# A change to a kernel

A Trainium2 kernel in raw Bass. Each change is traced through the code before it is run; then its result is given, and at the end why.

## The inputs

From the reference program:

~~~python
kernel_name = 'mk_xattn_ffn_d4_seqx_r4_f92e62'
~~~

The reference program's inputs, by name, type and shape:

~~~text
x: float32 [4, 1024, 256]
ctx_1024: float32 [4, 77, 256]
mask_1x1xSxS2_ik0: int32 [1, 1, 1024, 77]
L0_xattn_Wq: float32 [256, 256]
L0_xattn_bq: float32 [256]
L0_xattn_Wk: float32 [256, 256]
L0_xattn_bk: float32 [256]
L0_xattn_Wv: float32 [256, 256]
L0_xattn_bv: float32 [256]
L0_xattn_Wo: float32 [256, 256]
L0_xattn_bo: float32 [256]
L0_ffn_signatures_raw: float32 [64, 256]
L0_ffn_knot_values: float32 [8]
L0_ffn_temperature: float32 [1]
L0_ffn_compress_w1: float32 [256, 64]
L0_ffn_compress_b1: float32 [64]
L0_ffn_compress_w2: float32 [64, 2]
L0_ffn_compress_b2: float32 [2]
L0_ffn_spline_w1: float32 [64, 2, 16]
L0_ffn_spline_b1: float32 [64, 16]
L0_ffn_spline_w2: float32 [64, 16, 1]
L0_ffn_spline_b2: float32 [64, 1]
L0_ffn_directions: float32 [64, 256]
L0_ffn_norm_gamma: float32 [256]
L0_ffn_norm_beta: float32 [256]
L0_ffn_output_scale: float32 [1]
L1_xattn_Wq: float32 [256, 256]
L1_xattn_bq: float32 [256]
L1_xattn_Wk: float32 [256, 16]
L1_xattn_bk: float32 [16]
L1_xattn_Wv: float32 [256, 16]
L1_xattn_bv: float32 [16]
L1_xattn_Wo: float32 [256, 256]
L1_xattn_bo: float32 [256]
L1_ffn_router: float32 [256, 8]
L1_ffn_experts_gate: float32 [8, 256, 128]
L1_ffn_experts_up: float32 [8, 256, 128]
L1_ffn_experts_down: float32 [8, 128, 256]
L1_ffn_shared_gate: float32 [256, 256]
L1_ffn_shared_up: float32 [256, 256]
L1_ffn_shared_down: float32 [256, 256]
L2_xattn_w1_w: float32 [256, 256]
L2_xattn_w1_b: float32 [256]
L2_xattn_w2_w: float32 [256, 512]
L2_xattn_w2_b: float32 [256]
L2_ffn_group_centroids: float32 [8, 256]
L2_ffn_expert_centroids: float32 [32, 256]
L2_ffn_bias: float32 [32]
L2_ffn_wg: float32 [32, 256, 512]
L2_ffn_wu: float32 [32, 256, 512]
L2_ffn_wd: float32 [32, 512, 256]
L2_ffn_sg: float32 [256, 512]
L2_ffn_su: float32 [256, 512]
L2_ffn_sd: float32 [512, 256]
L3_xattn_w_out: float32 [256, 256]
L3_xattn_b_out: float32 [256]
L3_ffn_w1: float32 [1024, 256]
L3_ffn_conv_w: float32 [1024, 1, 3]
L3_ffn_conv_b: float32 [1024]
L3_ffn_w2: float32 [256, 1024]
~~~

## The kernel

This version passes the check below. Parts that the changes do not touch are left out, as marked.

~~~python
import concourse.bass as bass
from concourse import mybir
from contextlib import ExitStack
import numpy as np
f32 = mybir.dt.float32
bf16 = mybir.dt.bfloat16
i32 = mybir.dt.int32
u32 = mybir.dt.uint32
f32r = mybir.dt.float32r
ALU = mybir.AluOpType
ACT = mybir.ActivationFunctionType
AX = mybir.AxisListType.X
P = 128
B, S, D = 4, 1024, 256
KC = D // P
CTX, CTXP = 77, 80
# ... lines 17 to 21 left out
TOK = TT * P
# ... lines 23 to 26 left out
E2, G2, K2, HE = 32, 8, 4, 512
CAP = int(B * S / E2 * K2 * 1.25)
CT = CAP // P
# ... lines 30 to 34 left out
NPR = LAG + 1
UNITS = KC * TT
FFN2 = HE // P
# ... lines 38 to 47 left out
class Sems:
    def __init__(self, nc, ctx):
        self.nc, self.ctx, self.all = nc, ctx, []
    def one(self, name):
        s = self.ctx.enter_context(self.nc.semaphore(name))
        self.all.append(s.num)
        return s
    def pair(self, name):
        return [self.one(f"{name}{g}") for g in range(G)]
    def rezero(self):
        for n in sorted(self.all):
            if n - 1 not in self.all:
                m = n
                while m + 1 in self.all:
                    m += 1
                self.nc.gpsimd.sem_clear(range(n, m + 1))
        self.nc.all_engine_barrier()
# ... lines 65 to 68 left out
def build(nc, a, out):
    top = ExitStack()
    with top:
# ... lines 72 to 76 left out
        def sbt(name, shape, dt=f32, ctx=top):
            return ctx.enter_context(nc.sbuf_tensor(name, shape, dt))
        GP = [top.enter_context(nc.psum_tensor(f"GP{g}", [P, 1024], f32)) for g in range(G)]
        SC = [top.enter_context(nc.psum_tensor(f"SC{g}", [P, 1024], f32)) for g in range(G)]
        ident = sbt("ident", [P, P])
# ... lines 82 to 90 left out
        both = ExitStack()
        with both:
            late_in, zero_in = both.enter_context(nc.semaphore("late_in")), both.enter_context(nc.semaphore("zero_in"))
            W = shared_buffers(sbt, both)
# ... lines 95 to 148 left out
def three_products(nc, out, lhs, rhs, start, stop):
    for n, (l, r) in enumerate(((0, 0), (0, 1), (1, 0))):
        last = nc.tensor.matmul(out, lhs[l], rhs[r], start=start and n == 0, stop=stop and n == 2)
    return last
# ... lines 153 to 193 left out
def attention_dve(nc, dve, T, sm, n, link, SC):
    for slot in range(UNITS + 1):
        for g in range(G):
            u = slot
            if u < UNITS:
                src, pr = four_heads(SC[g][:, :]), heads(T[f"PR{u % NPR}"][g][:, :, :])
# ... lines 200 to 241 left out
SPLIT_WEIGHTS = (("wg1", KC, E1 * DE), ("wu1", KC, E1 * DE), ("wd1", E1 + KC, D), ("wsg1", KC, D), ("wsu1", KC, D),
# ... lines 243 to 256 left out
    w["before"] = sb("before", [P, P], bf16)
    w["onesb"] = sb("onesb", [P, P], bf16)
    return w
def attention_layers(W, late_in, zero_in, xmid, nc, a, sbt, GP, SC, ident, identb, onesf, headof, blockhead, eps, x1, buf, oute, slots, gates, out):
    ctx = ExitStack()
    with ctx:
# ... lines 263 to 267 left out
        router1, route2, iota32, count, ctxT, before, onesb = (W[n] for n in ("router1", "route2", "iota32", "count", "ctxT", "before", "onesb"))
# ... lines 269 to 296 left out
        HG = two("HG", [P, TOK])
# ... lines 298 to 311 left out
        with pre:
# ... lines 313 to 321 left out
            block = pre.enter_context(nc.Block())
# ... lines 323 to 345 left out
            def _(sp):
                for n, (dst, src) in enumerate(loads):
                    full = dst[:, :, :] if len(dst.shape) == 3 else dst[:, :]
                    sp.dma_start(full, src).then_inc(loaded, 16)
                for dst, src in parts:
                    sp.dma_start(dst, src).then_inc(loaded, 16)
                sp.wait_ge(zeroed, 1)
                first = [(ctxT[:, :, 0:CTX], ctxTv[0])] + [(Xin[g][:, :, :], xv[0, g]) for g in range(G)]
                for dst, src in first:
                    sp.dma_start(dst, src).then_inc(first_in, 16)
                for dst, src in late_loads(a, W):
                    sp.dma_start(dst, src).then_inc(late_in, 16)
                for e in range(NZERO):
                    sp.dma_start(buf[e * P * ZR * ZREP:(e + 1) * P * ZR * ZREP, :].rearrange("(p z r) n -> p z (r n)", p=P, r=ZR),
                                 bc_at(zeros[:, :], 1, ZREP))\
                        .then_inc(zero_in, 16)
                sp.wait_ge(first_in, 16 * len(first))
# ... lines 363 to 423 left out
            def _(act):
                act.wait_ge(loaded, 16 * nload)
                nc.scalar.activation(csq[:, :], cen[:, :], ACT.Square, accum_out=cn[:, :]).then_inc(cached, 1)
                act.wait_ge(cached, 1)
                nc.scalar.activation(cn[:, :], cn[:, :], ACT.Sqrt).then_inc(rooted, 1)
            @block.tensor
            def _(pe):
                pe.wait_ge(made, 1)
                pe.wait_ge(quant, 1)
                for k in range(KC):
                    last = nc.tensor.transpose(GP[0][:, k * NT:(k + 1) * NT], sgs[:, k * P:(k + 1) * P], ident[0:NT, 0:NT])
                last.then_inc(tr, 1)
                pe.wait_ge(norm, 1)
                n = G2 + E2
                for k in range(KC):
                    last = nc.tensor.transpose(GP[1][:, k * n:(k + 1) * n], cen[:, k * P:(k + 1) * P], ident[0:n, 0:n])
                last.then_inc(tr, 1)
        sm.rezero()
        with nc.Fori(0, B) as b:
            rnd = ExitStack()
# ... lines 444 to 454 left out
                    def _(sp):
                        nextb = (b + 1) % B
                        sp.wait_ge(kv_psum, 2)
                        sp.dma_start(ctxT[:, :, 0:CTX], ctxTv[bass.ds(nextb, 1)].squeeze(0)).then_inc(ctx_in, 16)
                        for g in range(G):
                            sp.wait_ge(sm["x_bias"][g], 1)
                            sp.wait_ge(sm["xn_ready"][g], 1)
                            sp.dma_start(Xin[g][:, :, :], xv[bass.ds(nextb, 1), g].squeeze(0)).then_inc(sm["x_in"][g], 16)
                        for g in range(G):
                            sp.wait_ge(sm["x_done"][g], 1)
                            sp.dma_start(xmidv[bass.ds(b, 1), g].squeeze(0), T["X"][g][:, :, :]).then_inc(sm["x_out"][g], 16)
                        sp.wait_ge(ctx_in, 16)
                        for g in range(G):
                            sp.wait_ge(sm["x_in"][g], 16)
                            sp.wait_ge(sm["x_out"][g], 16)
                    @block.gpsimd
                    def _(pool):
                        def add_row(g, row, ready, need):
                            pool.wait_ge(ready[g], need)
                            x = T["X"][g][:, :, :]
                            nc.gpsimd.tensor_tensor(x, x, bc_at(row[:, :], 1, TT), ALU.add).then_inc(sm["x_bias"][g], 1)
                        for g in range(G):
                            nc.gpsimd.tensor_tensor(T["X"][g][:, :, :], Xin[g][:, :, :], bc_at(bo0r[:, :], 1, TT), ALU.add).then_inc(sm["x_bias"][g], 1)
                        attention_pool(nc, pool, T, sm, 0)
                        for g in range(G):
                            add_row(g, betar, sm["xn_ready"], 2)
                        for g in range(G):
                            add_row(g, bo1r, sm["xn_ready"], 3)
                        attention_pool(nc, pool, T, sm, 1)
# ... lines 484 to 769 left out
def feed_forward_layers(W, late_in, zero_in, xmid, nc, a, sbt, GP, SC, ident, identb, onesf, headof, blockhead, eps, x1, buf, oute, slots, gates, out):
    ctx = ExitStack()
    with ctx:
# ... lines 773 to 782 left out
        high, low = ({n: sb(f"{n}_{part}", [P, k, c], f32r) for n, k, c in SPLIT_WEIGHTS} for part in ("hi", "lo"))
# ... lines 784 to 786 left out
        HG, HF = two("HG", [P, TOK]), two("HF", [P, TOK])
        Xin = two("Xin", [P, TT, D])
        ctxN = sb("ctxN", [CTXP, D])
        w1_2, w2_2, router1, route2, b1_2c, b2_2r, bias2r, iota32, count, ctxT, before, onesb = (
            W[n] for n in ("w1_2", "w2_2", "router1", "route2", "b1_2c", "b2_2r", "bias2r", "iota32", "count", "ctxT", "before", "onesb"))
# ... lines 792 to 808 left out
        with pre:
# ... lines 810 to 813 left out
            with nc.Block() as block:
                @block.sync
                def _(sp):
                    sp.dma_start(ctxT[:, :, 0:CTX], ctxTv[0]).then_inc(first_in, 16)
                    sp.dma_start(ctxN[0:CTX, :], a["ctx"][0]).then_inc(first_in, 16)
                    for g in range(G):
                        sp.dma_start(Xin[g][:, :, :], xmidv[0, g]).then_inc(first_in, 16)
                    sp.wait_ge(first_in, 16 * (2 + G))
                @block.scalar
                def _(act):
                    act.wait_ge(late_in, 16 * nlate)
                    for n, _, _ in SPLIT_WEIGHTS:
                        nc.scalar.activation(high[n][:, :, :], W[n], ACT.Copy).then_inc(split_high, 1)
                def low_halves(engine, eng, mine):
                    for i, (n, _, _) in enumerate(SPLIT_WEIGHTS):
                        if (n in by_pool) == mine:
                            engine.wait_ge(split_high, i + 1)
                            eng.tensor_tensor(low[n][:, :, :], W[n], high[n][:, :, :].bitcast(f32), ALU.subtract).then_inc(split_low, 1)
                @block.vector
                def _(dve):
                    for g in range(G):
                        nc.vector.memset(T["PR0"][g][:, :, :], 0.0)
                        nc.vector.memset(coef[g][:, :, :], 1.0)
                    low_halves(dve, nc.vector, False)
                @block.gpsimd
                def _(pool):
                    low_halves(pool, nc.gpsimd, True)
            sm.rezero()
        scattered = [ctx.enter_context(nc.semaphore(f"scattered{g}")) for g in range(G)]
        with nc.Fori(0, B) as b:
            rnd = ExitStack()
            with rnd:
# ... lines 846 to 851 left out
                vchain, achain, ctx_in, stored = (sm_all.one("f_" + n) for n in ("vchain", "achain", "ctx_in", "stored"))
                with nc.Block() as block:
                    @block.sync
                    def _(sp):
                        nextb = (b + 1) % B
                        for g in range(G):
                            sp.wait_ge(sm["x_copied"][g], 1)
                            sp.wait_ge(sm["xn_ready"][g], 1)
                            sp.dma_start(Xin[g][:, :, :], xmidv[bass.ds(nextb, 1), g].squeeze(0)).then_inc(sm["x_in"][g], 16)
                        for g in range(G):
                            sp.wait_ge(sm["ot_psum"][g], 1)
                        sp.dma_start(ctxT[:, :, 0:CTX], ctxTv[bass.ds(nextb, 1)].squeeze(0)).then_inc(ctx_in, 16)
                        sp.dma_start(ctxN[0:CTX, :], a["ctx"][bass.ds(nextb, 1)].squeeze(0)).then_inc(ctx_in, 16)
                        for g in range(G):
                            sp.wait_ge(sm["slots_ready"][g], 1)
                            sp.dma_start(slots[bass.ds(b * G + g, 1)].squeeze(0), slot_out[g][:, :, :].rearrange("p t k -> p (t k)")).then_inc(stored, 16)
                            sp.dma_start(gates[bass.ds(b * G + g, 1)].squeeze(0), gk[g][:, :, :].rearrange("p t k -> p (t k)")).then_inc(stored, 16)
                            sp.wait_ge(sm["dn_taken"][g], E1 + KC + FFN2)
                            sp.dma_start(x1v[bass.ds(b, 1), g].squeeze(0), T["X"][g][:, :, :]).then_inc(sm["x_out"][g], 16)
                        sp.wait_ge(ctx_in, 32)
                        sp.wait_ge(stored, 16 * 2 * G)
                        for g in range(G):
                            sp.wait_ge(sm["x_in"][g], 16)
                            sp.wait_ge(sm["x_out"][g], 16)
                    @block.gpsimd
                    def _(pool):
# ... lines 878 to 886 left out
                        def low_hidden(q):
                            for g in range(G):
                                hi, lo = Hs[g][q % 2]
                                pool.wait_ge(sm["h_high"][g], q + 1)
                                nc.gpsimd.tensor_tensor(lo[:, :], HF[g][:, :], hi[:, :].bitcast(f32), ALU.subtract).then_inc(sm["h_low"][g], 1)
# ... lines 892 to 915 left out
                    def _(act):
# ... lines 917 to 940 left out
                        def split_xt():
                            for g in range(G):
                                act.wait_ge(sm["xt_ready"][g], nxt[g])
                                nc.scalar.activation(XTs[g][0][:, :, :], T["XT"][g][:, :, :], ACT.Copy).then_inc(sm["xt_high"][g], 1)
                        def gated_steps(base, count, between=None):
                            for e in range(count):
                                q = base + e
                                for g in range(G):
                                    act.wait_ge(sm["gu_psum"][g], q + 1)
                                    if q:
                                        act.wait_ge(sm["h_mult"][g], q)
                                    nc.scalar.activation(HG[g][:, :], SC[g][:, 0:TOK], ACT.Silu).then_inc(sm["silu_ready"][g], 1)
                                if e == 0 and between is not None:
                                    between()
                                for g in range(G):
                                    act.wait_ge(sm["h_mult"][g], q + 1)
                                    if q >= 2:
                                        act.wait_ge(sm["dn_psum"][g], q - 1)
                                    nc.scalar.activation(Hs[g][q % 2][0][:, :], HF[g][:, :], ACT.Copy).then_inc(sm["h_high"][g], 1)
# ... lines 960 to 971 left out
                        for g in range(G):
                            act.wait_ge(sm["pt_psum"][g], 1)
                            nc.scalar.activation(T["PT"][g][:, :], GP[g][0:CTXP, 0:TOK], ACT.Copy).then_inc(sm["pt_ready"][g], 1)
                        for g in range(G):
                            act.wait_ge(sm["ot_psum"][g], 1)
                            nc.scalar.activation(T["OT"][g][:, :, :].rearrange("p k n -> p (k n)"), GP[g][:, :], ACT.Copy).then_inc(sm["ot_ready"][g], 1)
# ... lines 978 to 990 left out
                    def _(pe):
# ... lines 992 to 1017 left out
                        def gated(base, count, nsplit, between, gate_w, up_w, down_w):
                            def down(e):
                                q = base + e
                                for g in range(G):
                                    pe.wait_ge(sm["h_low"][g], q + 1)
                                    if q:
                                        pe.wait_ge(sm["dn_taken"][g], q)
                                    for t in range(TT):
                                        last = three_products(nc, GP[g][:, t * D:(t + 1) * D], [h[:, t * P:(t + 1) * P] for h in Hs[g][q % 2]],
                                                              [down_w(w, e) for w in WS], True, True)
                                    last.then_inc(sm["dn_psum"][g], 1)
                            for e in range(count):
                                q = base + e
                                for g in range(G):
                                    if e == 0:
                                        pe.wait_ge(sm["xt_low"][g], nsplit)
                                    if q:
                                        pe.wait_ge(sm["h_mult"][g], q)
# ... lines 1036 to 1039 left out
                                    last.then_inc(sm["gu_psum"][g], 1)
# ... lines 1041 to 1111 left out
                    @block.vector
                    def _(dve):
# ... lines 1114 to 1128 left out
                        def take_down(base, count, weight, low, between=None):
# ... lines 1130 to 1132 left out
                            def take(e):
                                for g in range(G):
                                    dve.wait_ge(sm["dn_psum"][g], base + e + 1)
# ... lines 1136 to 1138 left out
                                    last.then_inc(sm["dn_taken"][g], 1)
                                    dve.wait_ge(sm["dn_taken"][g], base + e + 1)
                            for e in range(count):
                                q = base + e
                                for g in range(G):
# ... lines 1144 to 1146 left out
                                    tt(HF[g][:, :], HG[g][:, :], SC[g][:, TOK:2 * TOK], ALU.mult).then_inc(sm["h_mult"][g], 1)
                                if low:
                                    for g in range(G):
                                        hi, lo = Hs[g][q % 2]
                                        dve.wait_ge(sm["h_high"][g], q + 1)
                                        tt(lo[:, :], HF[g][:, :], hi[:, :].bitcast(f32), ALU.subtract).then_inc(sm["h_low"][g], 1)
# ... lines 1153 to 1161 left out
                        for g in range(G):
# ... lines 1163 to 1166 left out
                            tt(prob[g][:, :, :], prob[g][:, :, :], bc_last(m1[g][:, :], E1), ALU.subtract).then_inc(sm["sub_ready"][g], 1)
# ... lines 1168 to 1186 left out
                        for g in range(G):
                            dve.wait_ge(sm["scores_ready"][g], 1)
                            src = SC[g][:, 0:TT * CTXP].rearrange("p (t k) -> p t k", k=CTXP)[:, :, 0:CTX]
                            link(nc.vector.reduce_max(T["mx"][g][:, 0:TT], src, AX))
                            tt(T["PR0"][g][:, 0:TT, 0:CTX], src, bc_last(T["mx"][g][:, 0:TT], CTX), ALU.subtract).then_inc(sm["shifted"][g], 1)
# ... lines 1192 to 1196 left out
                        for g in range(G):
# ... lines 1198 to 1201 left out
                            n = G2 + E2
# ... lines 1203 to 1219 left out
                            for t in range(TT):
                                e4 = rsc[g][:, t, G2:].rearrange("p (g e) -> p g e", g=G2)
                                last = tt(e4, e4, bc_last(gm[g][:, t, :], E2 // G2), ALU.mult)
                            link(last)
                            for t in range(TT):
                                e4 = rsc[g][:, t, G2:].rearrange("p (g e) -> p g e", g=G2)
                                last = tt(e4, e4, bc_last(gmb[g][:, t, :], E2 // G2), ALU.add)
# ... lines 1227 to 1234 left out
                            for t in range(TT):
                                last = tt(oh4[g][:, t, :, :], bc_at(iota32[:, :], 1, K2), bc_last(idxf[g][:, t, 0:K2], E2), ALU.is_equal)
# ... lines 1237 to 1239 left out
                            tt(gk[g][:, :, :], top8[g][:, :, 0:K2], bc_last(top8[g][:, :, 0], K2), ALU.subtract).then_inc(sm["g_sub"][g], 1)
                        def places():
                            for g in range(G):
                                dve.wait_ge(sm["pos_psum"][g], 1)
                                last = tt(Mf[g][:, :, :], GP[g][:, 0:TT * E2].rearrange("p (t e) -> p t e", e=E2), bc_at(count[:, :], 1, TT), ALU.add)
                                if g == G - 1:
                                    link(last)
                                    last = tt(count[:, :], count[:, :], GP[g][:, TT * E2:(TT + 1) * E2], ALU.add)
                                last.then_inc(sm["pos_taken"][g], 1)
                                dve.wait_ge(sm["pos_taken"][g], 1)
                            for g in range(G):
                                for t in range(TT):
                                    last = tt(ohp[g][:, t, :, :], oh4[g][:, t, :, :], bc_at(Mf[g][:, t, :], 1, K2), ALU.mult)
                                link(last)
                                link(nc.vector.reduce_sum(pos[g][:, :, :], ohp[g][:, :, :, :], AX))
                                link(tsc(keep[g][:, :, :], pos[g][:, :, :], float(CAP), None, ALU.is_lt))
                                base = slot[g][:, :, :]
                                link(tsc(base, idxf[g][:, :, 0:K2], float(CAP), None, ALU.mult))
                                link(tt(place[g][:, :, :], base, pos[g][:, :, :], ALU.add))
                                link(tsc(far[g][:, :, :], keep[g][:, :, :], -1e6, 1e6, ALU.mult, ALU.add))
                                link(tt(place[g][:, :, :], place[g][:, :, :], far[g][:, :, :], ALU.add))
                                nc.vector.tensor_copy(slot_in[g][:, :, :], place[g][:, :, :]).then_inc(sm["places_ready"][g], 1)
                                link(tsc(pos[g][:, :, :], pos[g][:, :, :], float(CAP - 1), None, ALU.min))
                                link(tt(base, base, pos[g][:, :, :], ALU.add))
                                link(nc.vector.tensor_copy(slot_out[g][:, :, :], base))
                                dve.wait_ge(sm["g_exp"][g], 1)
                                link(nc.vector.reduce_sum(m1[g][:, :], gk[g][:, :, :], AX))
                                link(nc.vector.reciprocal(m1[g][:, :], m1[g][:, :]))
                                link(tt(gk[g][:, :, :], gk[g][:, :, :], bc_last(m1[g][:, :], K2), ALU.mult))
# ... lines 1269 to 1275 stand in the diff
    ctx = ExitStack()
    with ctx:
        def two(name, shape, dt=f32):
            return [sbt(f"{name}_{i}", shape, dt, ctx) for i in range(2)]
# ... lines 1280 to 1286 stand in the diff
        rowsin, rowsout = two("rowsin", [P, CT, D]), two("rowsout", [P, CT, D])
        gate_w = [[w[:, 0, :].rearrange("p (k n) -> p k n", k=KC) for w in Wsp[i]] for i in range(2)]
        up_w = [[w[:, 1, :].rearrange("p (k n) -> p k n", k=KC) for w in Wsp[i]] for i in range(2)]
        down_w = [[w[:, 2, :].rearrange("p (h n) -> p h n", h=FFN2) for w in Wsp[i]] for i in range(2)]
        NU = FFN2 * NCH
# ... lines 1292 to 1457 stand in the diff
    EARLY = 0
    PH = 3
    BT = G * TT
    with ctx:
        def sb(name, shape, dt=f32):
            return sbt(name, shape, dt, ctx)
        def two(name, shape, dt=f32):
            return [sb(f"{name}_{g}", shape, dt) for g in range(G)]
        T = {}
        for name, shape in (("X", [P, TT, D]), ("XN", [P, TT, D]), ("XT", [P, KC, TOK]), ("OT", [P, KC, TOK]),
                            *((f"PR{i}", [P, HH, CTXP]) for i in range(NPR)), ("PT", [P, 2, BLK, P]), ("stats", [P, TT, 6]),
                            ("mv", [P, TT, 2]), ("sd", [P, TT]), ("rstd", [P, TT]), ("nw", [P, TT]), ("mx", [P, HH]),
                            *((f"rs{i}", [P, HH]) for i in range(NPR))):
            T[name] = two("L3" + name, shape)
        wo3, bo3r = sb("wo3", [P, KC, D]), sb("bo3r", [P, D])
        w1q, w2q = sb("w1q", [P, KC, DHID], f32r), sb("w2q", [P, NHC, D], bf16)
# ... lines 1474 to 1499 left out
        gathered = [ctx.enter_context(nc.semaphore(f"gathered{g}")) for g in range(G)]
# ... lines 1501 to 1517 left out
        def gather(g, t, picks):
            for k in picks:
                nc.gpsimd.indirect_dma_start(picked[g][:, t, k, :], None, oute[:, :],
                                             bass.IndirectOffsetOnAxis(ap=so[g][:, t, k:k + 1], axis=0)).then_inc(gathered[g], 16)
        pre = ExitStack()
        with pre:
            sm = Sems(nc, pre)
            loaded, summed, vchain, total, padded, slots_in, first_in, mask_in, ctx_in = (
                sm.one("p3_" + n) for n in ("loaded", "summed", "vchain", "total", "padded", "slots_in", "first_in", "mask_in", "ctx_in"))
            w1f = SL[:, 0:KC, :]
            w2f = SL[:, KC:KC + 2, :].rearrange("p a b -> p (a b)").rearrange("p (k d) -> p k d", d=D)
            part = sbt("part", [P, 2], ctx=pre)
            ws = sbt("ws", [P, 2], ctx=pre)
            with nc.Block() as block:
                @block.sync
                def _(sp):
# ... lines 1534 to 1537 left out
                    for dst, src in loads:
                        sp.dma_start(dst, src).then_inc(loaded, 16)
# ... lines 1540 to 1542 left out
                    ctx = [(ctxT[:, :, 0:CTX], ctxTv[0])]
                    ctx += [(ctxrows[p0:p0 + n, j, :], a["ctx"][0, c0:c0 + n, :]) for j, p0, c0, n in pieces]
                    for dst, src in ctx:
                        sp.dma_start(dst, src).then_inc(ctx_in, 16)
# ... lines 1547 to 1549 left out
                    for dst, src in first:
                        sp.dma_start(dst, src).then_inc(first_in, 16)
                    sp.wait_ge(first_in, 16 * len(first))
                @block.gpsimd
                def _(pool):
                    pool.wait_ge(slots_in, 16 * G)
                    for g in range(G):
                        for t in range(TT):
                            gather(g, t, range(K2))
                    for g in range(G):
                        pool.wait_ge(gathered[g], 16 * TT * K2)
                @block.vector
                def _(dve):
# ... lines 1563 to 1577 left out
                    for i, wm in enumerate((wm1, wm2)):
                        link(nc.vector.tensor_scalar(wm[:, :], GP[0][:, i:i + 1], 1.0 / (D * DHID), 1e-5, ALU.mult, ALU.max))
                        link(nc.vector.reciprocal(ws[:, i:i + 1], wm[:, :]))
                    for i, (w, q) in enumerate(((w1f, w1q[:, :, :]), (w2f, w2q[:, :, :]))):
                        link(nc.vector.tensor_scalar(w, w, ws[:, i:i + 1], MAGIC, ALU.mult, ALU.add))
                        link(nc.vector.tensor_scalar(w, w, MAGIC, -1.0, ALU.subtract, ALU.max))
# ... lines 1584 to 1592 left out
                @block.tensor
                def _(pe):
                    pe.wait_ge(summed, 1)
                    nc.tensor.matmul(GP[0][:, 0:2], onesf[:, :], part[:, :], start=True, stop=True).then_inc(total, 1)
            sm.rezero()
        with nc.Fori(0, B) as b:
            rnd = ExitStack()
            with rnd:
                sa = Sems(nc, rnd)
                sm = {n: sa.pair("l3_" + n) for n in ATTENTION_SEMS + (
                    "x_in", "x_out", "gates_in", "slots_in", "var_ready", "sd_ready", "xn_ready", "xt_psum", "xt_ready", "y_psum", "x_bias",
                    "xq_ready", "xq_high", "xq_low", "h_psum", "z0_ready", "z_ready", "s_ready",
                    "am_ready", "amt_psum", "s2_psum", "o_psum", "o_ready")}
                vchain, pchain, ctx_in, s2_ready, amx, pooled, rounded, q_ready = (
                    sa.one("l3_" + n) for n in ("vchain", "pchain", "ctx_in", "s2_ready", "amx", "pooled", "rounded", "q_ready"))
                with nc.Block() as block:
                    @block.sync
                    def _(sp):
                        nextb = (b + 1) % B
                        sp.dma_start(ctxT[:, :, 0:CTX], ctxTv[bass.ds(nextb, 1)].squeeze(0)).then_inc(ctx_in, 16)
                        for j, p0, c0, n in pieces:
                            sp.dma_start(ctxrows[p0:p0 + n, j, :], a["ctx"][bass.ds(nextb, 1), c0:c0 + n, :].squeeze(0)).then_inc(ctx_in, 16)
                        for g in range(G):
                            sp.dma_start(so[g][:, :, :].rearrange("p t k -> p (t k)"), slotv[bass.ds(nextb, 1), g].squeeze(0)).then_inc(sm["slots_in"][g], 16)
                        for g in range(G):
                            sp.dma_start(gk3[g][:, :, :].rearrange("p t k -> p (t k)"), gatev[bass.ds(nextb, 1), g].squeeze(0)).then_inc(sm["gates_in"][g], 16)
                        for g in range(G):
                            sp.wait_ge(sm["x_bias"][g], 1)
                            sp.wait_ge(sm["xn_ready"][g], 1)
                            sp.dma_start(Xin[g][:, :, :], x1v[bass.ds(nextb, 1), g].squeeze(0)).then_inc(sm["x_in"][g], 16)
                        for g in range(G):
                            sp.wait_ge(sm["o_ready"][g], 1)
                            sp.dma_start(ov[bass.ds(b, 1), g].squeeze(0), T["X"][g][:, :, :]).then_inc(sm["x_out"][g], 16)
                        for g in range(G):
                            sp.wait_ge(sm["x_out"][g], 16)
                    @block.gpsimd
                    def _(pool):
# ... lines 1630 to 1642 left out
                        def combine(g):
                            pool.wait_ge(sm["x_in"][g], 16)
# ... lines 1645 to 1656 left out
                    def _(act):
# ... lines 1658 to 1662 left out
                        for g in range(G):
                            act.wait_ge(sm["xt_psum"][g], 1)
                            nc.scalar.activation(T["XT"][g][:, :, :].rearrange("p k n -> p (k n)"), GP[g][:, :], ACT.Copy).then_inc(sm["xt_ready"][g], 1)
# ... lines 1666 to 1668 left out
                        for g in range(G):
                            act.wait_ge(sm["xt_psum"][g], 2)
                            nc.scalar.activation(XQ[g][0][:, :, :].rearrange("p k n -> p (k n)"), GP[g][:, :], ACT.Copy).then_inc(sm["xq_high"][g], 1)
                        for h in range(NHC):
                            z = Z[h % 2]
                            act.wait_ge(sm["h_psum"][h % 2], h // 2 + 1)
                            if h >= 2:
                                act.wait_ge(sm["s_ready"][h % 2], h // 2)
                            nc.scalar.activation(z[:, :], SC[h % 2][:, :], ACT.Identity, bias=cbc[:, h:h + 1], scale=cwc[:, h, 1:2]).then_inc(sm["z0_ready"][h % 2], 1)
                            if h:
                                p = h - 1
                                act.wait_ge(sm["z_ready"][p % 2], p // 2 + 1)
                                nc.scalar.activation(SL[:, p, :], Z[p % 2][:, :], ACT.Silu).then_inc(sm["s_ready"][p % 2], 1)
                        p = NHC - 1
                        act.wait_ge(sm["z_ready"][p % 2], p // 2 + 1)
                        nc.scalar.activation(SL[:, p, :], Z[p % 2][:, :], ACT.Silu).then_inc(sm["s_ready"][p % 2], 1)
                        for g in range(G):
                            act.wait_ge(sm["s2_psum"][g], 1)
                            nc.scalar.activation(S2B[:, g * TOK:(g + 1) * TOK], GP[g][:, 0:TOK], ACT.Copy).then_inc(s2_ready, 1)
# ... lines 1688 to 1693 left out
                    def _(pe):
# ... lines 1695 to 1700 left out
                        attention_pe(nc, pe, T, sm, 0, T["XT"], lambda g: pe.wait_ge(sm["xt_ready"][g], 1), Kbd, Vbd, SC, GP, ident,
# ... lines 1702 to 1743 left out
                    def _(dve):
# ... lines 1745 to 1773 left out
                        for g in range(G):
                            dve.wait_ge(sm["xq_high"][g], 1)
                            hi, lo = (v[:, :, :].rearrange("p k n -> p (k n)") for v in XQ[g])
                            tt(lo, GP[g][:, :], hi.bitcast(f32), ALU.subtract).then_inc(sm["xq_low"][g], 1)
# ... lines 1778 to 1782 left out
                        for i in range(2):
                            dve.wait_ge(sm["s_ready"][i], NHC // 2)
# ... lines 1785 to 1852 left out
~~~

## The check

Each version is built for the chip and then run in the instruction-level simulator with its race detector on. The run must end, and the outputs must be finite and agree with the reference within bounds. A version can fail by a data race, a semaphore race, a deadlock, NaN or inf, wrong values, a read of memory that it has not written, or a refusal by the build. The simulator fills memory that was never written with NaN and refuses most reads of bytes that still belong to an earlier tile.

## Change 1, to the kernel above

~~~diff
--- before.py
+++ after.py
@@ -1269,7 +1269,6 @@
                                 tt(gk[g][:, :, :], gk[g][:, :, :], keep[g][:, :, :], ALU.mult).then_inc(sm["slots_ready"][g], 1)
                         take_down(E1 + KC, FFN2, lambda g, t, e: 1.0, True, places)
                 sm_all.rezero()
-EU = 16
 NCH = 2
 CC = CAP // NCH
 def experts(nc, a, sbt, GP, SC, ident, identb, onesf, headof, blockhead, eps, x1, buf, oute, slots, gates, out):
@@ -1280,7 +1279,6 @@
         NW = 3
         Wraw = two("Wraw", [P, NW, KC * HE])
         Wsp = [[sbt(f"W{part}_{i}", [P, NW, KC * HE], f32r, ctx) for part in ("hi", "lo")] for i in range(2)]
-        XE = sbt("XE", [P, KC, CAP], f32, ctx)
         Xsp = [[sbt(f"X{part}_{i}", [P, KC, CAP], f32r, ctx) for part in ("hi", "lo")] for i in range(2)]
         Hsp = [[sbt(f"H{part}_{i}", [P, FFN2, CAP], f32r, ctx) for part in ("hi", "lo")] for i in range(2)]
         SG, HF = two("SG", [P, CC]), two("HF", [P, CC])
@@ -1292,166 +1290,157 @@
         DOWN_AT, ROWS_AT = 1, 3
         rowsv = buf.rearrange("(e t p) d -> e p t d", p=P, t=CT)
         outv = oute.rearrange("(e t p) d -> e p t d", p=P, t=CT)
-        with nc.Fori(0, E2 // EU) as r:
-            rnd = ExitStack()
-            with rnd:
-                sa = Sems(nc, rnd)
-                t_psum, t_ready, gu_psum, s_ready, h_mult, h_made, dn_psum, dn_taken, w_high, w_split, x_high, x_split, x_low, h_high = (
-                    sa.one("e_" + n) for n in ("t_psum", "t_ready", "gu_psum", "s_ready", "h_mult", "h_made", "dn_psum", "dn_taken",
-                                               "w_high", "w_split", "x_high", "x_split", "x_low", "h_high"))
-                w_in, x_in, stored = sa.pair("e_w_in"), sa.pair("e_x_in"), sa.pair("e_stored")
-                with nc.Block() as block:
-                    @block.sync
-                    def _(sp):
-                        def load(j):
-                            e, i = r * EU + j, j % 2
-                            if j >= 2:
-                                sp.wait_ge(t_psum, j - 1)
-                            sp.dma_start(rowsin[i][:, :, :], rowsv[bass.ds(e, 1)].squeeze(0)).then_inc(x_in[i], 16)
-                            if j >= 2:
-                                sp.wait_ge(w_split, j - 1)
-                            for n, w in enumerate((a["L2_wg"], a["L2_wu"], a["L2_wd"])):
-                                k = FFN2 if n == 2 else KC
-                                sp.dma_start(Wraw[i][:, n, :].rearrange("p (k n) -> p k n", k=k),
-                                             w.rearrange("e (k p) n -> e p k n", p=P)[bass.ds(e, 1)].squeeze(0)).then_inc(w_in[i], 16)
-                        load(0)
-                        for j in range(EU):
-                            if j + 1 < EU:
-                                load(j + 1)
-                            if j:
-                                sp.wait_ge(dn_taken, j)
-                                sp.dma_start(outv[bass.ds(r * EU + j - 1, 1)].squeeze(0), rowsout[(j - 1) % 2][:, :, :]).then_inc(stored[(j - 1) % 2], 16)
-                        sp.wait_ge(dn_taken, EU)
-                        sp.dma_start(outv[bass.ds(r * EU + EU - 1, 1)].squeeze(0), rowsout[(EU - 1) % 2][:, :, :]).then_inc(stored[(EU - 1) % 2], 16)
-                        for i in range(2):
-                            sp.wait_ge(stored[i], 16 * (EU // 2))
-                    @block.tensor
-                    def _(pe):
-                        def transpose_rows(j):
-                            pe.wait_ge(x_in[j % 2], 16 * (j // 2 + 1))
-                            if j >= 2:
-                                pe.wait_ge(dn_taken, j - 1)
-                            for k in range(KC):
-                                for t in range(CT):
-                                    last = nc.tensor.transpose(GP[k][:, t * P:(t + 1) * P], rowsin[j % 2][:, t, k * P:(k + 1) * P], ident[:, :])
-                            last.then_inc(t_psum, 1)
-                        def down(j):
-                            i = j % 2
-                            pe.wait_ge(h_made, (j + 1) * NU)
-                            pe.wait_ge(t_ready, min(j + 2, EU))
+        rnd = ExitStack()
+        with rnd:
+            sa = Sems(nc, rnd)
+            t_psum, x_high, x_low, gu_psum, s_ready, h_mult, h_high, h_made, dn_psum, dn_taken, w_high, w_split = (
+                sa.one("e_" + n) for n in ("t_psum", "x_high", "x_low", "gu_psum", "s_ready", "h_mult", "h_high", "h_made", "dn_psum",
+                                           "dn_taken", "w_high", "w_split"))
+            w_in, x_in, stored = sa.pair("e_w_in"), sa.pair("e_x_in"), sa.pair("e_stored")
+            with nc.Block() as block:
+                @block.sync
+                def _(sp):
+                    def load(j):
+                        i = j % 2
+                        if j >= 2:
+                            sp.wait_ge(t_psum, j - 1)
+                        sp.dma_start(rowsin[i][:, :, :], rowsv[j]).then_inc(x_in[i], 16)
+                        if j >= 2:
+                            sp.wait_ge(w_split, NW * (j - 1))
+                        for n, w in enumerate((a["L2_wg"], a["L2_wu"], a["L2_wd"])):
+                            k = FFN2 if n == 2 else KC
+                            sp.dma_start(Wraw[i][:, n, :].rearrange("p (k n) -> p k n", k=k),
+                                         w.rearrange("e (k p) n -> e p k n", p=P)[j]).then_inc(w_in[i], 16)
+                    load(0)
+                    for j in range(E2):
+                        if j + 1 < E2:
+                            load(j + 1)
+                        if j:
+                            sp.wait_ge(dn_taken, j)
+                            sp.dma_start(outv[j - 1], rowsout[(j - 1) % 2][:, :, :]).then_inc(stored[(j - 1) % 2], 16)
+                    sp.wait_ge(dn_taken, E2)
+                    sp.dma_start(outv[E2 - 1], rowsout[(E2 - 1) % 2][:, :, :]).then_inc(stored[(E2 - 1) % 2], 16)
+                    for i in range(2):
+                        sp.wait_ge(stored[i], 16 * (E2 // 2))
+                @block.tensor
+                def _(pe):
+                    def transpose_rows(j):
+                        pe.wait_ge(x_in[j % 2], 16 * (j // 2 + 1))
+                        if j >= 2:
+                            pe.wait_ge(dn_taken, j - 1)
+                        for k in range(KC):
                             for t in range(CT):
-                                o = (GP[0] if t < 4 else GP[1])[:, (t % 4) * D:(t % 4 + 1) * D]
-                                for h in range(FFN2):
-                                    last = three_products(nc, o, [v[:, h, t * P:(t + 1) * P] for v in Hsp[i]], [w[:, h, :] for w in down_w[i]],
-                                                          h == 0, h == FFN2 - 1)
-                            last.then_inc(dn_psum, 1)
-                        transpose_rows(0)
-                        for j in range(EU):
-                            i = j % 2
-                            pe.wait_ge(w_split, j + 1)
-                            pe.wait_ge(x_split, j + 1)
-                            pe.wait_ge(x_low, j + 1)
-                            for u in range(NU):
-                                h, n = u // NCH, u % NCH
-                                q = j * NU + u
-                                if q >= 2:
-                                    pe.wait_ge(h_mult, q - 1)
-                                for o, W in ((0, gate_w[i]), (512, up_w[i])):
-                                    for k in range(KC):
-                                        last = three_products(nc, SC[u % 2][:, o:o + CC], [w[:, k, h * P:(h + 1) * P] for w in W],
-                                                              [x[:, k, n * CC:(n + 1) * CC] for x in Xsp[i]], k == 0, k == KC - 1)
-                                last.then_inc(gu_psum, 1)
-                                if u == DOWN_AT and j:
-                                    down(j - 1)
-                                if u == ROWS_AT and j + 1 < EU:
-                                    transpose_rows(j + 1)
-                        down(EU - 1)
-                    @block.scalar
-                    def _(act):
-                        def take_rows(j):
+                                last = nc.tensor.transpose(GP[k][:, t * P:(t + 1) * P], rowsin[j % 2][:, t, k * P:(k + 1) * P], ident[:, :])
+                        last.then_inc(t_psum, 1)
+                    def down(j):
+                        i = j % 2
+                        pe.wait_ge(h_made, (j + 1) * NU)
+                        pe.wait_ge(x_low, min(j + 2, E2) * KC)
+                        for t in range(CT):
+                            o = (GP[0] if t < 4 else GP[1])[:, (t % 4) * D:(t % 4 + 1) * D]
+                            for h in range(FFN2):
+                                last = three_products(nc, o, [v[:, h, t * P:(t + 1) * P] for v in Hsp[i]], [w[:, h, :] for w in down_w[i]],
+                                                      h == 0, h == FFN2 - 1)
+                        last.then_inc(dn_psum, 1)
+                    transpose_rows(0)
+                    for j in range(E2):
+                        i = j % 2
+                        pe.wait_ge(w_split, NW * j + 2)
+                        pe.wait_ge(x_low, KC * (j + 1))
+                        for u in range(NU):
+                            h, n = u // NCH, u % NCH
+                            q = j * NU + u
+                            if q >= 2:
+                                pe.wait_ge(h_mult, q - 1)
+                            for o, W in ((0, gate_w[i]), (512, up_w[i])):
+                                for k in range(KC):
+                                    last = three_products(nc, SC[u % 2][:, o:o + CC], [w[:, k, h * P:(h + 1) * P] for w in W],
+                                                          [x[:, k, n * CC:(n + 1) * CC] for x in Xsp[i]], k == 0, k == KC - 1)
+                            last.then_inc(gu_psum, 1)
+                            if u == DOWN_AT and j:
+                                down(j - 1)
+                            if u == ROWS_AT and j + 1 < E2:
+                                transpose_rows(j + 1)
+                    pe.wait_ge(w_split, NW * E2)
+                    down(E2 - 1)
+                @block.scalar
+                def _(act):
+                    def weights_high(j, n):
+                        if n == 0:
+                            act.wait_ge(w_in[j % 2], 16 * NW * (j // 2 + 1))
+                        if n == 2 and j >= 2:
+                            act.wait_ge(dn_psum, j - 1)
+                        nc.scalar.activation(Wsp[j % 2][0][:, n, :], Wraw[j % 2][:, n, :], ACT.Copy).then_inc(w_high, 1)
+                    def rows_high(j, k):
+                        if k == 0:
                             act.wait_ge(t_psum, j + 1)
-                            if j:
-                                act.wait_ge(x_split, j)
-                                act.wait_ge(x_low, j)
-                            for k in range(KC):
-                                last = nc.scalar.activation(XE[:, k, :], GP[k][:, 0:CAP], ACT.Copy)
-                            last.then_inc(t_ready, 1)
-                        take_rows(0)
-                        for j in range(EU):
-                            for u in range(NU):
-                                q = j * NU + u
-                                act.wait_ge(gu_psum, q + 1)
-                                if q >= 2:
-                                    act.wait_ge(h_mult, q - 1)
-                                nc.scalar.activation(SG[u % 2][:, :], SC[u % 2][:, 0:CC], ACT.Silu).then_inc(s_ready, 1)
-                                if u == ROWS_AT and j + 1 < EU:
-                                    take_rows(j + 1)
-                    @block.gpsimd
-                    def _(pool):
-                        for j in range(EU):
-                            i = j % 2
-                            for n in range(NW):
-                                pool.wait_ge(w_high, NW * j + n + 1)
-                                last = nc.gpsimd.tensor_tensor(Wsp[i][1][:, n, :], Wraw[i][:, n, :], Wsp[i][0][:, n, :].bitcast(f32), ALU.subtract)
-                            last.then_inc(w_split, 1)
-                            pool.wait_ge(x_high, 2 * j + 1)
-                            nc.gpsimd.tensor_tensor(Xsp[i][1][:, 0, :], XE[:, 0, :], Xsp[i][0][:, 0, :].bitcast(f32), ALU.subtract).then_inc(x_split, 1)
-                    @block.vector
-                    def _(dve):
-                        def high(dst, src):
-                            return nc.vector.tensor_copy(dst, src)
-                        def weights_high(j, n):
-                            if n == 0:
-                                dve.wait_ge(w_in[j % 2], 16 * NW * (j // 2 + 1))
-                            high(Wsp[j % 2][0][:, n, :], Wraw[j % 2][:, n, :]).then_inc(w_high, 1)
-                        def rows_high(j):
-                            dve.wait_ge(t_ready, j + 1)
-                            for k in range(KC):
-                                high(Xsp[j % 2][0][:, k, :], XE[:, k, :]).then_inc(x_high, 1)
-                        def rows_low(j):
-                            dve.wait_ge(x_high, 2 * j + 2)
-                            nc.vector.tensor_tensor(Xsp[j % 2][1][:, 1, :], XE[:, 1, :], Xsp[j % 2][0][:, 1, :].bitcast(f32), ALU.subtract).then_inc(x_low, 1)
-                        def take_output(j):
-                            dve.wait_ge(dn_psum, j + 1)
-                            if j >= 2:
-                                dve.wait_ge(stored[j % 2], 16 * (j // 2))
-                            nc.vector.tensor_copy(rowsout[j % 2][:, 0:4, :].rearrange("p t d -> p (t d)"), GP[0][:, :])
-                            nc.vector.tensor_copy(rowsout[j % 2][:, 4, :], GP[1][:, 0:D]).then_inc(dn_taken, 1)
-                        rows_high(0)
-                        rows_low(0)
-                        for n in range(NW):
-                            weights_high(0, n)
-                        def halves(q):
-                            h, n = q % NU // NCH, q % NCH
-                            return (v[:, h, n * CC:(n + 1) * CC] for v in Hsp[q // NU % 2])
-                        def hidden_low(q):
-                            hi_, lo_ = halves(q)
-                            dve.wait_ge(h_high, q + 1)
-                            nc.vector.tensor_tensor(lo_, HF[q % 2][:, :], hi_.bitcast(f32), ALU.subtract).then_inc(h_made, 1)
-                        for j in range(EU):
-                            for u in range(NU):
-                                q = j * NU + u
-                                dve.wait_ge(s_ready, q + 1)
-                                if q >= 2:
-                                    dve.wait_ge(h_made, q - 1)
-                                nc.vector.tensor_tensor(HF[u % 2][:, :], SG[u % 2][:, :], SC[u % 2][:, 512:512 + CC], ALU.mult).then_inc(h_mult, 1)
-                                if q:
-                                    hidden_low(q - 1)
-                                dve.wait_ge(h_mult, q + 1)
-                                hi_, _ = halves(q)
-                                high(hi_, HF[u % 2][:, :]).then_inc(h_high, 1)
-                                if u == DOWN_AT and j:
+                        nc.scalar.activation(Xsp[j % 2][0][:, k, :], GP[k][:, 0:CAP], ACT.Copy).then_inc(x_high, 1)
+                    def hidden_high(q):
+                        h, n = q % NU // NCH, q % NCH
+                        act.wait_ge(h_mult, q + 1)
+                        if q >= 2 * NU and q % NU == 0:
+                            act.wait_ge(dn_psum, q // NU - 1)
+                        nc.scalar.activation(Hsp[q // NU % 2][0][:, h, n * CC:(n + 1) * CC], HF[q % 2][:, :], ACT.Copy).then_inc(h_high, 1)
+                    for k in range(KC):
+                        rows_high(0, k)
+                    for n in range(NW):
+                        weights_high(0, n)
+                    for j in range(E2):
+                        for u in range(NU):
+                            q = j * NU + u
+                            act.wait_ge(gu_psum, q + 1)
+                            if q >= 2:
+                                act.wait_ge(h_mult, q - 1)
+                            nc.scalar.activation(SG[u % 2][:, :], SC[u % 2][:, 0:CC], ACT.Silu).then_inc(s_ready, 1)
+                            if j + 1 < E2 and u in (ROWS_AT + 1, ROWS_AT + 2):
+                                rows_high(j + 1, u - ROWS_AT - 1)
+                            hidden_high(q)
+                            if u == DOWN_AT and j + 1 < E2:
+                                for n in range(NW):
+                                    weights_high(j + 1, n)
+                @block.vector
+                def _(dve):
+                    def weights_low(j, n):
+                        dve.wait_ge(w_high, NW * j + n + 1)
+                        nc.vector.tensor_tensor(Wsp[j % 2][1][:, n, :], Wraw[j % 2][:, n, :], Wsp[j % 2][0][:, n, :].bitcast(f32), ALU.subtract)\
+                            .then_inc(w_split, 1)
+                    def rows_low(j, k):
+                        dve.wait_ge(x_high, KC * j + k + 1)
+                        nc.vector.tensor_tensor(Xsp[j % 2][1][:, k, :], GP[k][:, 0:CAP], Xsp[j % 2][0][:, k, :].bitcast(f32), ALU.subtract)\
+                            .then_inc(x_low, 1)
+                    def take_output(j):
+                        dve.wait_ge(dn_psum, j + 1)
+                        if j >= 2:
+                            dve.wait_ge(stored[j % 2], 16 * (j // 2))
+                        nc.vector.tensor_copy(rowsout[j % 2][:, 0:4, :].rearrange("p t d -> p (t d)"), GP[0][:, :])
+                        nc.vector.tensor_copy(rowsout[j % 2][:, 4, :], GP[1][:, 0:D]).then_inc(dn_taken, 1)
+                    def hidden_low(q):
+                        h, n = q % NU // NCH, q % NCH
+                        hi_, lo_ = (v[:, h, n * CC:(n + 1) * CC] for v in Hsp[q // NU % 2])
+                        dve.wait_ge(h_high, q + 1)
+                        nc.vector.tensor_tensor(lo_, HF[q % 2][:, :], hi_.bitcast(f32), ALU.subtract).then_inc(h_made, 1)
+                    for k in range(KC):
+                        rows_low(0, k)
+                    for n in range(NW):
+                        weights_low(0, n)
+                    for j in range(E2):
+                        for u in range(NU):
+                            q = j * NU + u
+                            dve.wait_ge(s_ready, q + 1)
+                            if q >= 2:
+                                dve.wait_ge(h_made, q - 1)
+                            nc.vector.tensor_tensor(HF[u % 2][:, :], SG[u % 2][:, :], SC[u % 2][:, 512:512 + CC], ALU.mult).then_inc(h_mult, 1)
+                            if j + 1 < E2 and u in (ROWS_AT + 1, ROWS_AT + 2):
+                                rows_low(j + 1, u - ROWS_AT - 1)
+                            hidden_low(q)
+                            if u == DOWN_AT:
+                                if j + 1 < E2:
+                                    for n in range(NW):
+                                        weights_low(j + 1, n)
+                                if j:
                                     take_output(j - 1)
-                                if j + 1 < EU:
-                                    if u in (2, 3, 4):
-                                        weights_high(j + 1, u - 2)
-                                    if u == ROWS_AT + 1:
-                                        rows_high(j + 1)
-                                    if u == ROWS_AT + 2:
-                                        rows_low(j + 1)
-                        hidden_low(EU * NU - 1)
-                        take_output(EU - 1)
-                sa.rezero()
+                    take_output(E2 - 1)
+            sa.rezero()
 def layer_3(nc, a, sbt, GP, SC, ident, identb, onesf, headof, blockhead, eps, x1, buf, oute, slots, gates, out):
     ctx = ExitStack()
     NHC = DHID // P
~~~

### Trace

1. Hunks in order.
 - `EU = 16` is removed.
 - `XE` is removed from SBUF. `Xsp`, `Hsp`, `Wsp`, `SG`, `HF`, `rowsin` and `rowsout` stay.
 - The `nc.Fori(0, E2 // EU)` loop becomes a full Python unroll over `E2`. The semaphore set changes: `t_ready`, `x_split` go, and `x_low`, `w_split` count finer.
 - sync: static indices, and `w_split` waits scaled by `NW`.
 - tensor: `down` waits `x_low`, units wait `w_split` at `NW * j + 2`, and the last `down` waits `NW * E2`.
 - scalar: now writes the high halves of weights, rows (from `GP[k]`) and hidden.
 - gpsimd: the block is removed.
 - vector: now writes all low halves, the row ones reading `GP[k]`.
 - `sa.rezero()` runs once.

2. Constants. `CAP` = 4*1024/32*4*1.25 = 640, so `CT` = 5 and `CC` = 320. `FFN2` = 4, `NU` = 8, `KC` = 2, `NW` = 3. `GP[k]` is 4 KiB, two banks; so is `SC[i]`, with gate at columns 0:320 (first bank) and up at 512:832 (second). Every visible use of `EU`, `XE`, `x_split` and `t_ready` in `experts` is replaced. SBUF only shrinks.

3. Legality. Is an ACT copy into f32r, or a DVE subtract with a PSUM input, allowed? `nc.scalar.activation(XQ[g][0]...GP[g][:, :], ACT.Copy)` writes f32r from PSUM over two banks, and `tt(lo, GP[g][:, :], hi.bitcast(f32), ALU.subtract)` reads it the same way. The Trainium skill (PSUM) allows VectorE one PSUM tensor input; here `GP[k]` is the only one, `Xsp` being SBUF. `rowsv[j]` drops the first dim, giving p t d, and the weight view gives p k n; both match their destinations.

4. sync waits. `load(j)` for j=2 waits `t_psum` >= 1 (rows 0 transposed) before overwriting `rowsin[0]`, then `w_split` >= 3 (all three low halves of expert 0, each after its high half) before `Wraw[0]`. Middle j=17: 16 and 48. Last j=31: 30 and 90. All cover expert j-2. Can two loads share one `w_in[i]` count? `load(j+2)` issues its weights only after `w_split` >= 3(j+1), which follows ACT's wait for 48*(j//2+1), so no. For `x_in`, `t_psum` >= j+1 closes it likewise. At the end `w_in` is 768 and `stored` 16*16 = 256, equal to the final wait. The Trainium skill does not give a semaphore ceiling; `w_in` reached 48*8 = 384 in the passing form.

5. tensor, weights. Unit 0 of j waits `w_split` >= 3j+2, so gate and up low are ready. The wd half is not covered for expert j, so is `down(j)` exposed? `down(j-1)` runs after unit 1 of j and needs 3(j-1)+3 = 3j, already below 3j+2. The final `down(31)` has `pe.wait_ge(w_split, NW * E2)` = 96. Closed.

6. Overwriting `Wsp`. `weights_high(j+1, n)` runs on ACT after unit 1 of j and targets the buffer of expert j-1. For n=0,1 ACT has passed `gu_psum` >= 8j+2, so all gate and up products of j-1 are complete. For n=2, j+1 >= 2 waits `dn_psum` >= j, which is `down(j-1)`. Example j=1: `dn_psum` >= 1. The DVE low half follows through `w_high`. Closed.

7. GP turnover. Transposes of row set 0 give `t_psum`=1; ACT `rows_high(0,0)` and `(0,1)` read `GP[0]`, `GP[1]`; DVE `rows_low(0,k)` waits `x_high` >= k+1. Can ACT and DVE meet in one bank? ACT on k=1 and DVE on k=0 touch different tensors, and the same k is ordered by `x_high`. In iteration j, `down(j-1)` waits `x_low` >= 2(j+1), so row set j is out of GP. `transpose_rows(j+1)` waits `dn_taken` >= j, meaning `take_output(j-1)` is done. For j=0 there was no down, and PE passed `x_low` >= 2. `down(31)` waits min(33,32)*2 = 64, the exact total. ACT's next GP read waits `t_psum` >= j+2, after that take. No collision found.
 In `down`, each output range finishes its h loop before the next range starts in the same bank, so a `first_mm` clear does not break an open sum.

8. SC, SG, HF. PE at q waits `h_mult` >= q-1, so multiply q-2 has read SC, and it came after Silu q-2 through `s_ready`. ACT Silu q has the same wait before rewriting `SG[q%2]`. Silu reads the first bank while DVE reads the second bank, after `s_ready`. HF: multiply q waits `h_made` >= q-1, so `hidden_low(q-2)` finished, itself after `hidden_high(q-2)`. Is the same-engine HF write-to-read pair safe on DVE? `hidden_low(q)` waits `h_high` >= q+1, and ACT gave that only after `h_mult` >= q+1, a completion increment from the multiply. Closed.

9. Xsp and Hsp. `rows_high(j+1, k)` at units 4 and 5 overwrites the buffer of j-1, whose products ACT saw through `gu_psum`. `hidden_high(16)` waits `dn_psum` >= 1, and `hidden_high(248)` waits >= 30; each covers the down of expert j-2. Later units of the expert follow on ACT's FIFO queue, and the low halves follow `h_high`.

10. Deadlock search at unit 1 of j. DVE: multiply, `hidden_low`, `weights_low(j+1, 0..2)`, then `take_output(j-1)`. DVE stands on `w_high`; ACT stands on `dn_psum` >= j. Does `down(j-1)` need anything behind DVE's position? It waits `h_made` >= 8j, reached in unit 7 of j-1 because `hidden_low` is no longer delayed a unit, and `x_low` >= 2(j+1), reached at unit 5 of j-1. It does not wait `dn_taken`. `w_in` for j+1 needs SP past its store of j-2, which waits `dn_taken` >= j-1, given in unit 1 of j-1. No cycle.
 Unit 4: ACT does Silu, `rows_high`, `hidden_high`; DVE does multiply, `rows_low`, `hidden_low`: the same order. PE has already queued the transposes after unit 3, needing `dn_taken` >= j from unit 1. Clear.
 First trip: ACT does rows 0 then weights 0, DVE the same; PE needs `w_split` >= 2 and `x_low` >= 2. Last trip j=31: no load, no rows, `take_output(30)`, then `take_output(31)` with `dn_psum` >= 32.

11. Outputs. `take_output(j)` waits `stored[j%2]` >= 16*(j//2); for j=31 that is 240, 15 stores of odd experts. The store waits `dn_taken` >= j+1, incremented by the second copy on DVE's strict FIFO. One store per slot is in flight, so counts are unambiguous.

12. Counts and clears: each compute semaphore has one incrementing engine. At the end every DMA increment is awaited (stores by SP; `x_in` and `w_in` by PE and ACT) before the Block ends and `sa.rezero()` clears. Removing the Pool body takes `x_split` and its waits with it; `x_low` now covers both k.

13. Weighing. The arithmetic is the same high/low split, with every range written: 2 row halves, 3 weight halves and 8 hidden units per expert. The riskiest new access is the direct GP read by `rows_high`/`rows_low` beside the reuse of GP by `down`; it is closed by `pe.wait_ge(x_low, min(j + 2, E2) * KC)` and by the `dn_taken` wait in `transpose_rows`. What is left is an unseen builder limit on the longer unroll. The forecast is that the version passes.

Verdict before the run: it passes the check (chance of passing: 91 in 100).

### Result

The version passed the check. It also gave the right result on a Trainium2 chip.

## Why change 1 passed

A near version failed with a data race:

~~~text
PsumBankConflict: PSUM bank conflict (core 0): DVE READ(GP0) and the earlier Activation READ(GP0) both use PSUM bank 0, partitions 0-31, and nothing orders them: the earlier instruction is Activation instruction #912 and engine DVE is only synchronized with Activation instructions through #911.
Prior Instruction I-10459 : ACT Activation out=[dt.float32r@Xhi_0_set+320:[[1280, 128], [1, 320]]] in=[dt.float32@GP0_set+320:[[1024, 128], [1, 320]], 0, 1, 0] func=ActivationFunctionType.Copy  update:S[e_x_high]++1
[cut]
~~~

From that version to this one (the hunks that bear on the fault; 2 others are left out):

~~~diff
--- before.py
+++ after.py
@@ -1372,9 +1372,8 @@
                             act.wait_ge(dn_psum, j - 1)
                         nc.scalar.activation(Wsp[j % 2][0][:, n, :], Wraw[j % 2][:, n, :], ACT.Copy).then_inc(w_high, 1)
-                    def rows_high(j, k, n):
-                        if k == 0 and n == 0:
+                    def rows_high(j, k):
+                        if k == 0:
                             act.wait_ge(t_psum, j + 1)
-                        nc.scalar.activation(Xsp[j % 2][0][:, k, n * CC:(n + 1) * CC], GP[k][:, n * CC:(n + 1) * CC], ACT.Copy)\
-                            .then_inc(x_high, 1)
+                        nc.scalar.activation(Xsp[j % 2][0][:, k, :], GP[k][:, 0:CAP], ACT.Copy).then_inc(x_high, 1)
                     def hidden_high(q):
                         h, n = q % NU // NCH, q % NCH
@@ -1384,6 +1383,5 @@
                         nc.scalar.activation(Hsp[q // NU % 2][0][:, h, n * CC:(n + 1) * CC], HF[q % 2][:, :], ACT.Copy).then_inc(h_high, 1)
                     for k in range(KC):
-                        for n in range(NCH):
-                            rows_high(0, k, n)
+                        rows_high(0, k)
                     for n in range(NW):
                         weights_high(0, n)
@@ -1395,7 +1393,6 @@
                                 act.wait_ge(h_mult, q - 1)
                             nc.scalar.activation(SG[u % 2][:, :], SC[u % 2][:, 0:CC], ACT.Silu).then_inc(s_ready, 1)
-                            if j + 1 < E2 and u >= NU - KC * NCH:
-                                v = u - (NU - KC * NCH)
-                                rows_high(j + 1, v // NCH, v % NCH)
+                            if j + 1 < E2 and u in (ROWS_AT + 1, ROWS_AT + 2):
+                                rows_high(j + 1, u - ROWS_AT - 1)
                             hidden_high(q)
                             if u == DOWN_AT and j + 1 < E2:
@@ -1408,8 +1405,7 @@
                         nc.vector.tensor_tensor(Wsp[j % 2][1][:, n, :], Wraw[j % 2][:, n, :], Wsp[j % 2][0][:, n, :].bitcast(f32), ALU.subtract)\
                             .then_inc(w_split, 1)
-                    def rows_low(j, k, n):
-                        s = slice(n * CC, (n + 1) * CC)
-                        dve.wait_ge(x_high, KC * NCH * j + k * NCH + n + 1)
-                        nc.vector.tensor_tensor(Xsp[j % 2][1][:, k, s], GP[k][:, s], Xsp[j % 2][0][:, k, s].bitcast(f32), ALU.subtract)\
+                    def rows_low(j, k):
+                        dve.wait_ge(x_high, KC * j + k + 1)
+                        nc.vector.tensor_tensor(Xsp[j % 2][1][:, k, :], GP[k][:, 0:CAP], Xsp[j % 2][0][:, k, :].bitcast(f32), ALU.subtract)\
                             .then_inc(x_low, 1)
                     def take_output(j):
@@ -1425,6 +1421,5 @@
                         nc.vector.tensor_tensor(lo_, HF[q % 2][:, :], hi_.bitcast(f32), ALU.subtract).then_inc(h_made, 1)
                     for k in range(KC):
-                        for n in range(NCH):
-                            rows_low(0, k, n)
+                        rows_low(0, k)
                     for n in range(NW):
                         weights_low(0, n)
@@ -1436,7 +1431,6 @@
                                 dve.wait_ge(h_made, q - 1)
                             nc.vector.tensor_tensor(HF[u % 2][:, :], SG[u % 2][:, :], SC[u % 2][:, 512:512 + CC], ALU.mult).then_inc(h_mult, 1)
-                            if j + 1 < E2 and u >= NU - KC * NCH:
-                                v = u - (NU - KC * NCH)
-                                rows_low(j + 1, v // NCH, v % NCH)
+                            if j + 1 < E2 and u in (ROWS_AT + 1, ROWS_AT + 2):
+                                rows_low(j + 1, u - ROWS_AT - 1)
                             hidden_low(q)
                             if u == DOWN_AT:
~~~

The easiest place to break was the two engines' reading of `GP[k]`. ScalarE copies the high half out of PSUM and VectorE subtracts from the same bytes. In this version `rows_high(j, k)` reads all of `GP[k][:, 0:CAP]` in one instruction. `dve.wait_ge(x_high, KC * j + k + 1)` holds `rows_low(j, k)` until that read is complete. While `rows_low(j, 0)` reads `GP[0]`, the only part of `GP` that ScalarE can be reading is `GP[1]`, which lies in other banks.

The near version cut each `GP[k]` at column 320, but a bank holds 512 fp32 columns. Its second piece, columns 320 to 639, starts in the first bank of `GP[k]` (bank 0 for `GP[0]`), where the first piece also lies. The message shows ScalarE reading `GP0_set+320` for 320 columns, with VectorE synchronized only through #911. The VectorE read is likely `rows_low(0, 0, 0)`: its wait needs just `x_high` 1, and in the prologue the two ScalarE copies follow each other directly.

The deciding rule is on the PSUM skill page and in the message: two engines must be ordered per bank and quadrant, two reads included. The page says such a collision raises an error on trn2 and mostly returns wrong data to the readers. The near version on a chip: not run.

The trace in hindsight. The forecast was right. Step 7 decided it: it asked whether ScalarE and VectorE can meet in one bank, and closed that by separate tensors for different k and by `x_high` for the same k. That is the exact hazard the near version hit. Recounted and holding: 48 and 90 for `w_split`, 768 for `w_in`, 256 and 240 for `stored`, 64 for `x_low`, 30 for `dn_psum`. Two doubts stayed open, the semaphore ceiling in step 4 and the "unseen builder limit on the longer unroll" in step 13. The build and simulator pass settle the builder limit, and the correct chip run settles both for these counts.

To carry over. When a PSUM read by one engine is split so that another engine can follow piece by piece, check the cut against the 512-column fp32 bank. Pieces that share a bank and quadrant need an order even when both engines only read disjoint columns.
